# A change to a kernel

A Trainium2 kernel in Tile for eight cores. Each change is traced through the code before it is run; then its result is given, and at the end why.

## The inputs

From the reference program:

~~~python
kernel_name = 'mk_vit_tower_d1_tok_img512_r4_fbbe28'
~~~

The reference program's inputs, by name, type and shape, before any split over the cores:

~~~text
x: bfloat16 [8, 1, 128, 128]
L0_tok_W1_w: bfloat16 [128, 256]
L0_tok_W1_b: bfloat16 [128]
L0_tok_W1_sw: bfloat16 [128, 256]
L0_tok_W1_sb: bfloat16 [128]
L0_tok_W2_w: bfloat16 [128, 256]
L0_tok_W2_b: bfloat16 [128]
L0_tok_W2_sw: bfloat16 [128, 256]
L0_tok_W2_sb: bfloat16 [128]
L0_tok_W3_w: bfloat16 [128, 128]
L0_tok_W3_b: bfloat16 [128]
L0_tok_eps_in1: bfloat16 [256]
L0_tok_eps_out1: bfloat16 [128]
L0_tok_eps_in2: bfloat16 [256]
L0_tok_eps_out2: bfloat16 [128]
L0_attn_Wqkv: bfloat16 [384, 128]
L0_attn_bqkv: bfloat16 [384]
L0_attn_Wproj: bfloat16 [128, 128]
L0_attn_bproj: bfloat16 [128]
L0_ffn_ln_g: bfloat16 [128]
L0_ffn_ln_b: bfloat16 [128]
L0_ffn_wg_group: bfloat16 [128, 4]
L0_ffn_wg_inner: bfloat16 [4, 128, 8]
L0_ffn_W1: bfloat16 [4, 8, 128, 512]
L0_ffn_b1: bfloat16 [4, 8, 512]
L0_ffn_W2: bfloat16 [4, 8, 512, 128]
L0_ffn_b2: bfloat16 [4, 8, 128]
L0_ffn_gln_g: bfloat16 [4, 128]
L0_ffn_gln_b: bfloat16 [4, 128]
~~~

## The kernel

This version passes the check below.

~~~python
import math
import ml_dtypes
import numpy as np
from concourse import bass, mybir
BF = mybir.dt.bfloat16
F32 = mybir.dt.float32
A = mybir.ActivationFunctionType
OP = mybir.AluOpType
AX = mybir.AxisListType
EPS = 1e-5
EPS2 = EPS * EPS / (1 + EPS)
def input_shard_spec():
    g = ("core_a", "core_b")
    return {
        "x": (("core_a", "core_b", "hbm"), None, None, None),
        "L0_ffn_W1": (g, "hbm", None, None),
        "L0_ffn_W2": (g, "hbm", None, None),
        "L0_ffn_b1": (g, "hbm", None),
        "L0_ffn_b2": (g, "hbm", None),
    }
def _hilo(a):
    hi = a.astype(ml_dtypes.bfloat16)
    lo = (a - hi.astype(np.float64)).astype(ml_dtypes.bfloat16)
    return hi, lo
def _split3(v):
    p = []
    for _ in range(3):
        p.append(float(ml_dtypes.bfloat16(v - sum(p))))
    return p
def _order():
    return np.arange(64).reshape(16, 2, 2).transpose(1, 0, 2).reshape(64)
def _consts():
    bf = ml_dtypes.bfloat16
    pos = np.arange(64, dtype=np.float64)[:, None]
    div = np.exp(np.arange(0, 128, 2, dtype=np.float64) * (-math.log(10000.0) / 128))
    pe = np.stack([np.sin(pos * div), np.cos(pos * div)], -1).reshape(64, 128)
    pe = pe[_order()]
    h1, l1 = _hilo((pe - pe.mean(1, keepdims=True)).T)
    h2, l2 = _hilo(pe)
    c1 = np.concatenate([h1, l1, np.concatenate([h2, l2], 0)], 1).astype(bf)
    fr = 1.0 / 10000.0 ** (np.arange(0, 16, 2, dtype=np.float64) / 16)
    th = np.outer(_order().astype(np.float64), fr)
    idx = (np.arange(128) % 16) // 2
    m0 = np.arange(128) % 32 < 16
    cf = np.zeros((128, 131), np.float32)
    cf[:, 0:64] = np.cos(th)[:, idx].T
    cf[:, 64:128] = np.sin(th)[:, idx].T
    cf[:, 128] = 0.25 * m0
    cf[:, 129] = 0.25 * ~m0
    cf[:, 130] = 1.0
    return c1, cf
def kernel(tc, ins, outs):
    nc = tc.nc
    T, V, S, G, SP = nc.tensor, nc.vector, nc.scalar, nc.gpsimd, nc.sync
    out = outs[0]
    c1_d, cf_d = [nc.inline_tensor(a, name=n) for a, n in zip(_consts(), ("c1", "cf"))]
    i_ = lambda n: ins["L0_" + n]
    col = lambda d: d.rearrange("(c p) -> p c", p=128)
    with (
        tc.manual_schedule(),
        tc.sbuf_pool(name="sb", bufs=1) as pool,
        tc.psum_pool(name="ps", bufs=1) as pp,
    ):
        def sb(shape, dt, name):
            return pool.tile(shape, dt, name=name)
        def mm(o, l, r, start=True, stop=True, **k):
            return T.matmul(o, l, r, start=start, stop=stop, **k)
        bc = lambda ap, n: ap.to_broadcast([128, n])
        zall = sb([128, 2, 8, 32], BF, "zall")
        wall = nc.dram_tensor("wall", [32, 2, 8, 32], BF)
        recs = [sb([128, 2, 8, 32], BF, f"rec{e}") for e in range(4)]
        every = [sb([128, 256], BF, f"every{h}") for h in range(2)]
        hct_ = pp.tile([128, 512], F32, name="hct")
        res_ = pp.tile([128, 512], F32, name="res")
        hct, res = hct_[:, 0:64], res_[0:64, 0:128]
        def bank(pl, name, tag, bufs):
            return pl.tile([128, 512], F32, name=name, tag=tag, bufs=bufs)
        xt = sb([8, 8, 256], BF, "xt")
        cc1 = sb([128, 640], BF, "cc1")
        cen, eye = cc1[:, 0:128], cc1[:, 128:256]
        cf = sb([128, 131], F32, "cf")
        w1 = sb([128, 256], BF, "w1")
        w2 = sb([128, 256], BF, "w2")
        sw1 = sb([128, 256], BF, "sw1")
        sw2 = sb([128, 256], BF, "sw2")
        eps = sb([128, 6], BF, "eps")
        bb = sb([128, 2], BF, "bb")
        sbb = sb([128, 2], BF, "sbb")
        w3 = sb([128, 128], BF, "w3")
        wqkv = sb([128, 3, 128], BF, "wqkv")
        wproj = sb([128, 128], BF, "wproj")
        bcols = sb([128, 5], BF, "bcols")
        wgi = sb([128, 4, 8], BF, "wgi")
        wgg = sb([128, 4], BF, "wgg")
        lng = sb([128, 2], BF, "lng")
        glng = sb([128, 4], BF, "glng")
        glnb = sb([128, 128], BF, "glnb")
        fw1 = sb([128, 4, 512], BF, "fw1")
        fw2 = sb([128, 4, 4, 128], BF, "fw2")
        fb1 = sb([128, 4, 4], BF, "fb1")
        fb2 = sb([128, 4], BF, "fb2")
        S.preload_act_table_set("abs_reciprocal_sqrt_and_small")
        onesb = sb([128, 128], BF, "onesb")
        V.memset(onesb[:], 1.0)
        G.dma_start(out=eps[:, 2:4], in_=col(i_("tok_eps_in2")))
        G.affine_select(
            out=eye, in_=onesb[:], pattern=[[-1, 128]], compare_op=OP.is_equal, fill=0.0, base=0, channel_multiplier=1
        )
        for k in range(2):
            G.dma_start(out=sbb[:, k : k + 1], in_=col(i_(f"tok_W{k + 1}_sb")))
            G.dma_start(out=bb[:, k : k + 1], in_=col(i_(f"tok_W{k + 1}_b")))
        G.dma_start(out=cc1[:, 384:640], in_=c1_d[:, :])
        G.dma_start(out=cf[:], in_=cf_d[:, :])
        ld = lambda o, i: SP.dma_start(out=o, in_=i)
        ld(eps[:, 4:5], col(i_("tok_eps_out1")))
        ld(eps[:, 5:6], col(i_("tok_eps_out2")))
        ld(eps[:, 0:2], col(i_("tok_eps_in1")))
        ld(xt[:].rearrange("b a (r c) -> b (a r) c", c=16), ins["x"][0, 0].rearrange("h (b c) -> b h c", c=16))
        ld(w1[:], i_("tok_W1_w")[:, :])
        ld(sw1[:], i_("tok_W1_sw")[:, :])
        ld(w2[:], i_("tok_W2_w")[:, :])
        ld(sw2[:], i_("tok_W2_sw")[:, :])
        ld(w3[:], i_("tok_W3_w")[:, :])
        ld(wqkv[:, 0:2, :], i_("attn_Wqkv")[0:256, :].rearrange("(t p) c -> p t c", p=128))
        ld(bcols[:, 1:4], col(i_("attn_bqkv")))
        ld(bcols[:, 0:1], col(i_("tok_W3_b")))
        ld(wqkv[:, 2, :], i_("attn_Wqkv")[256:384, :])
        ld(wproj[:], i_("attn_Wproj")[:, :])
        ld(bcols[:, 4:5], col(i_("attn_bproj")))
        ld(lng[:, 0:1], col(i_("ffn_ln_g")))
        ld(lng[:, 1:2], col(i_("ffn_ln_b")))
        ld(wgi[:], i_("ffn_wg_inner").rearrange("g d e -> d g e"))
        ld(wgg[:], i_("ffn_wg_group")[:, :])
        ld(fw1[:], i_("ffn_W1").rearrange("a b d h -> d (a b) h"))
        ld(fb1[:], i_("ffn_b1").rearrange("a b (p c) -> p (a b) c", c=4))
        ld(fw2[:], i_("ffn_W2").rearrange("a b (p c) d -> p (a b) c d", c=4))
        ld(fb2[:], i_("ffn_b2").rearrange("a b d -> d (a b)"))
        ld(glng[:], i_("ffn_gln_g").rearrange("g d -> d g"))
        V.memset(glnb[:], 0.0)
        ld(glnb[32:36, :], i_("ffn_gln_b")[:, :])
        pid = SP.partition_id()
        epsc = sb([128, 1], F32, "epsc")
        V.memset(epsc[:], 2.0**-60)
        epsw = sb([128, 2, 128], BF, "epsw")
        epsr = sb([128, 2], BF, "epsr")
        V.memset(epsw[:], 0.0)
        V.memset(epsr[:], 0.0)
        for k in (3, 2, 1):
            for n, v in enumerate((EPS, EPS2)):
                V.memset(epsw[0:k, n, :], _split3(v)[k - 1])
                V.memset(epsr[0:k, 1 - n : 2 - n], _split3(v)[k - 1])
        onef = sb([128, 128], BF, "onef")
        V.memset(onef[:], 1.0)
        onesd = sb([128, 128], BF, "onesd")
        V.memset(onesd[:], 1.0 / 128)
        browb = sb([64, 40], F32, "browb")
        G.memset(browb[:], 0.0)
        G.memset(browb[:, 36:40], -1e30)
        gwall = sb([128, 40], F32, "gwall")
        wt = sb([128, 128], BF, "wt")
        fr = sb([128, 128], BF, "fr")
        wtT = sb([128, 128], BF, "wtT")
        bhi, blo = sb([128, 128], BF, "bhi"), sb([128, 128], BF, "blo")
        G.memset(gwall[:], 0.0)
        vblk = sb([128, 640], BF, "vblk")
        oblk = sb([128, 640], BF, "oblk")
        G.memset(vblk[:], 0.0)
        G.memset(oblk[:], 0.0)
        def blk(tl, s2):
            v = tl[s2 * 64 : s2 * 64 + 64, :].rearrange("p (a x) -> p a x", x=320)[:, :, s2 * 32 : s2 * 32 + 288]
            return v.rearrange("p a (t y) -> p a t y", y=144)[:, :, :, 0:16]
        V.tensor_scalar(out=cen, in0=eye, scalar1=-1.0 / 128, scalar2=None, op0=OP.add)
        e2 = eye.rearrange("p (i two) -> p i two", two=2)
        p2 = cc1[:, 256:384].rearrange("p (i two) -> p i two", two=2)
        V.tensor_scalar(out=p2[:, :, 0], in0=e2[:, :, 1], scalar1=-1.0, scalar2=None, op0=OP.mult)
        V.tensor_copy(p2[:, :, 1], e2[:, :, 0])
        neye = sb([128, 128], BF, "neye")
        S.activation(neye[:], eye, A.Copy, scale=-1.0)
        eye2 = sb([128, 64], BF, "eye2")
        eyef = sb([128, 128], F32, "eyef")
        S.activation(eyef[:], eye, A.Copy)
        dms = []
        def dm(n):
            for _ in range(n):
                mm(res_[:, 128:256], eye, eye, start=not dms, skip_group_check=True)
                dms.append(1)
        pxy_cm = tc.psum_pool(name="pxy", bufs=1)
        pxy = pxy_cm.__enter__()
        pair = lambda n: pxy.tile([128, 2, 512], F32, name=n, tag="xy")
        pa_cm = tc.psum_pool(name="pa", bufs=1)
        pa = pa_cm.__enter__()
        dm(19)
        ab = sb([128, 6], F32, "ab")
        fe = sb([128, 6], F32, "fe")
        V.scalar_tensor_tensor(out=ab[:], in0=eps[:], scalar=-1.0, in1=eps[:], op0=OP.mult, op1=OP.max)
        S.activation(ab[:], ab[:], A.Abs_reciprocal_sqrt, bias=epsc[:])
        S.preload_act_table_set("mish")
        px = pair("px")[:, 0, 0:128].rearrange("p (c t) -> p c t", c=2)
        for c in range(2):
            for k in range(8):
                mm(
                    px[:, c, :].rearrange("p (h k b j) -> p k b h j", h=2, k=8, b=2)[:, k],
                    xt[:, k, c * 128 : (c + 1) * 128], eye[:8, :8].rearrange("p (b h j) -> p b h j", b=2, h=2),
                )
        xT = sb([128, 2, 64], BF, "xT")
        V.tensor_tensor(out=fe[:], in0=ab[:], in1=eps[:], op=OP.mult)
        deo = sb([128, 2, 128], BF, "deo")
        for j in range(2):
            V.tensor_scalar(out=deo[:, j, :], in0=eye, scalar1=fe[:, 4 + j : 5 + j], scalar2=None, op0=OP.mult)
        V.tensor_copy(xT[:], px)
        xe = sb([128, 2, 2, 64], BF, "xe")
        def scale_x(j):
            V.tensor_tensor(
                out=xe[:, j], in0=px, in1=fe[:, 2 * j : 2 * j + 2].unsqueeze(2).to_broadcast([128, 2, 64]), op=OP.mult
            )
        wT = sb([128, 2, 2, 2, 128], BF, "wT")
        wtile = lambda n: bank(pa, n, "w", 4)
        def tr(n, m, rh):
            d = wtile(n)[:, 0:256].rearrange("p (c h) -> p c h", c=2)
            for c in range(2):
                mm(d[:, c, :], m[:, c * 128 : (c + 1) * 128], rh)
            return d
        bn = sb([128, 2], F32, "bn")
        def bias(j):
            V.scalar_tensor_tensor(
                out=bn[:, j : j + 1], in0=sbb[:, j : j + 1], scalar=fe[:, 4 + j : 5 + j], in1=bb[:, j : j + 1],
                op0=OP.mult, op1=OP.add,
            )
        def linear(j, k, g_):
            for c in range(2):
                mm(g_, wT[:, j, k, c, :], (xe[:, j] if k else xT)[:, c, :], start=k + c == 0, stop=k + c == 2)
        d0 = tr("pw0", w1, eye)
        S.activation(wT[:, 0, 0], d0, A.Copy)
        scale_x(0)
        bias(0)
        d1 = tr("psw0", sw1, deo[:, 0, :])
        V.tensor_copy(wT[:, 0, 1], d1)
        d2 = tr("pw1", w2, eye)
        S.activation(wT[:, 1, 0], d2, A.Copy)
        scale_x(1)
        dm(1)
        d3 = tr("psw1", sw2, deo[:, 1, :])
        S.activation(wT[:, 1, 1], d3, A.Copy)
        pg0 = wtile("pg0")[:, 0:64]
        linear(0, 0, pg0)
        linear(0, 1, pg0)
        p3 = wtile("p3")
        mm(p3[:, 0:256], w3[:], cc1[:, 0:256])
        gate = sb([128, 64], F32, "gate")
        S.activation(gate[:], pg0, A.Mish, bias=bn[:, 0:1])
        bias(1)
        w3T = sb([128, 2, 128], BF, "w3T")
        S.activation(w3T[:].rearrange("p a b -> p (a b)"), p3[:, 0:256], A.Copy)
        pg1 = wtile("pg1")[:, 0:64]
        linear(1, 0, pg1)
        linear(1, 1, pg1)
        wqT = sb([128, 5, 128], BF, "wqT")
        pq = [wtile(f"pq{t}") for t in range(2)]
        for t in (1, 0):
            mm(pq[t][:, 0:256], wqkv[:, t, :], cc1[:, 128:384])
        S.activation(wqT[:, 2:4, :].rearrange("p a b -> p (a b)"), pq[1][:, 0:256], A.Copy)
        S.preload_act_table_set("abs_reciprocal_sqrt_and_small")
        xi = sb([128, 64], BF, "xi")
        V.scalar_tensor_tensor(out=xi[:], in0=pg1, scalar=bn[:, 1:2], in1=gate[:], op0=OP.add, op1=OP.mult)
        mm(hct, eye, cc1[:, 384:448], stop=False)
        mm(hct, eye, cc1[:, 448:512], start=False, stop=False)
        pb = wtile("pb")[:, 0:6].rearrange("p (b a) -> p b a", a=2)
        for ty in range(2):
            w = cc1[:, 128 + ty * 128 : 256 + ty * 128]
            for b in range(3):
                mm(pb[:, b, ty : ty + 1], w, bcols[:, 1 + b // 2 : 2 + b // 2])
        mm(hct, cen, bc(bcols[:, 0:1], 64), start=False, stop=False)
        mm(hct, w3T[:, 0, :], xi[:], start=False)
        V.tensor_copy(wqT[:, 0:2, :].rearrange("p a b -> p (a b)"), pq[0][:, 0:256])
        pv = wtile("pv")[:, 0:64]
        mm(pv, epsw[:, 0, :], onef[:, 0:64], stop=False)
        pbm = sb([128, 3, 2], F32, "pbm")
        V.tensor_tensor(out=pbm[:], in0=pb, in1=cf[:, 128:131].unsqueeze(2).to_broadcast([128, 3, 2]), op=OP.mult)
        hs = sb([128, 64], BF, "hs")
        V.tensor_copy(hs[:], hct)
        sq = sb([128, 64], BF, "sq")
        V.tensor_tensor(out=sq[:], in0=hs[:], in1=hs[:], op=OP.mult)
        par = sb([128, 2, 64], BF, "par")
        G.tensor_copy(par[:], cf[:, 128:130].unsqueeze(2).to_broadcast([128, 2, 64]))
        rb = sb([128, 3, 64], BF, "rb")
        rbt = sb([128, 3, 2, 64], F32, "rbt")
        G.tensor_tensor(
            out=rbt[:], in0=cf[:, 0:128].rearrange("p (k c) -> p k c", k=2).unsqueeze(1).to_broadcast([128, 3, 2, 64]),
            in1=pbm[:].unsqueeze(3).to_broadcast([128, 3, 2, 64]), op=OP.mult,
        )
        G.tensor_tensor(out=rb[:], in0=rbt[:, :, 0, :], in1=rbt[:, :, 1, :], op=OP.add)
        G.tensor_tensor(out=eye2[:], in0=eye[:, 0:64], in1=eye[:, 64:128], op=OP.add)
        for s2 in range(2):
            G.memset(blk(oblk, s2), 1.0)
        for t in (wt, wtT, fr, bhi, blo):
            G.memset(t[:], 0.0)
        pqk = [wtile(n)[:, 0:128].rearrange("p (b t) -> p b t", b=2) for n in ("pqq", "pqk")]
        for qk in (0, 1):
            for ty in range(2):
                mm(pqk[qk][:, ty, :], wqT[:, 2 * qk + ty, :], hs[:])
        mm(pv, onesd[:], sq[:], start=False)
        pvp = pair("pvp")
        mm(pvp[:, 0, 0:128], wqkv[:, 2, :], eye)
        mm(pvp[:, 1, 0:256], wproj[:], cc1[:, 0:256])
        dm(16)
        rsm = sb([128, 64], F32, "rsm")
        S.activation(rsm[:], pv, A.Abs_reciprocal_sqrt)
        wpT = sb([128, 2, 128], BF, "wpT")
        S.activation(wqT[:, 4, :], pvp[:, 0, 0:128], A.Copy)
        S.activation(wpT[:].rearrange("p a b -> p (a b)"), pvp[:, 1, 0:256], A.Copy)
        S.preload_act_table_set("natural_log_exp_and_others")
        rt = sb([128, 2, 2, 64], F32, "rt")
        cs = cf[:, 0:128].rearrange("p (a b) -> p a b", a=2)
        rot = sb([128, 2, 64], F32, "rot")
        for qk in (0, 1):
            V.tensor_tensor(out=rt[:, qk], in0=pqk[qk], in1=cs, op=OP.mult)
        for qk in (0, 1):
            V.tensor_tensor(out=rot[:, qk, :], in0=rt[:, qk, 0, :], in1=rt[:, qk, 1, :], op=OP.add)
        kr = sb([128, 64], BF, "kr")
        qr = sb([128, 64], BF, "qr")
        qm = sb([128, 2, 64], BF, "qm")
        for qk, t in enumerate((qr, kr)):
            V.tensor_tensor(out=t[:], in0=rot[:, qk, :], in1=rsm[:], op=OP.mult)
        V.tensor_tensor(out=qm[:], in0=qr[:].unsqueeze(1).to_broadcast([128, 2, 64]), in1=par[:], op=OP.mult)
        aT = sb([128, 2, 64], BF, "aT")
        V.tensor_tensor(
            out=aT[:], in0=hs[:].unsqueeze(1).to_broadcast([128, 2, 64]),
            in1=rsm[:].unsqueeze(1).to_broadcast([128, 2, 64]), op=OP.mult,
        )
        pa_cm.__exit__(None, None, None)
        pb_cm = tc.psum_pool(name="pb", bufs=1, reuse_waits="tile")
        pbp = pb_cm.__enter__()
        PS = pbp.tile([128, 4, 512], F32, name="PS")
        PT = pair("PT")
        qs = [rb[:, 0:2, :].rearrange("p a b -> p (a b)"), qm[:].rearrange("p a b -> p (a b)")]
        ks = [rb[:, 2, :], kr[:]]
        pn = lambda s: PS[:, s, 0:64]
        pt = lambda s: PT[(s % 2) * 64 : (s % 2) * 64 + 64, s // 2, 0:128]
        rows = lambda s: slice(32 * s, 32 * s + 32)
        terms = ((0, 0), (0, 1), (1, 1), (1, 0))
        for n, (a, b) in enumerate(terms):
            for s in range(4):
                mm(pn(s), qs[a][rows(s), :], ks[b][rows(s), :], start=n == 0, stop=n == 3, tile_position=(32 * s, 0))
        mx = sb([128, 4], BF, "mx")
        V.reduce_max(out=mx[:], in_=PS[:, :, 0:64], axis=AX.X)
        for n, (a, b) in enumerate(terms):
            for s in range(4):
                mm(
                    pt(s), ks[b][rows(s), :], qs[a][rows(s), :], start=n == 0, stop=False,
                    tile_position=(32 * s, 64 * (s % 2)),
                )
        pvv = hct_[:, 128:256]
        mm(pvv, aT[:].rearrange("p a b -> p (a b)"), wqT[:, 4, :], start=False, skip_group_check=True)
        dm(2)
        for s in range(4):
            mm(pt(s), mx[:, s : s + 1].to_broadcast([128, 64]), neye[:], start=False, tile_position=(0, 64 * (s % 2)))
        for s2 in range(2):
            src = pvv[s2 * 64 : s2 * 64 + 64, :].rearrange("p (a x t d) -> p a x t d", a=2, x=2, t=2)[:, :, s2]
            V.tensor_copy(blk(vblk, s2), src)
        pT = sb([128, 2, 2, 64], BF, "pT")
        S.activation(pT[:].rearrange("p a t q -> p a (t q)"), PT[:, :, 0:128], A.Exp)
        S.preload_act_table_set("abs_reciprocal_sqrt_and_small")
        mm(res, eye2[:], cc1[:, 512:640], stop=False)
        for b in (0, 4):
            mm(res, bc(bcols[:, b : b + 1], 64), eye, start=False, stop=False)
        pb_cm.__exit__(None, None, None)
        pd_cm = tc.psum_pool(name="pd", bufs=1, reuse_waits="tile")
        pd = pd_cm.__enter__()
        pz, po, pbr = bank(pd, "pz", "z", 1)[:, 0:64], bank(pd, "po", "o", 1)[:, 0:64], bank(pd, "pbr", "b", 1)[0:64, 0:32]
        pv2 = bank(pd, "pv2", "v", 1)[:, 0:64]
        for o, bl in ((pz, oblk), (po, vblk)):
            for j in range(4):
                mm(o, bl[:, j * 128 : (j + 1) * 128], pT[:, j // 2, j % 2, :], start=j == 0, stop=j == 3)
        gsc = sb([128, 1], F32, "gsc")
        V.tensor_scalar(out=gsc[:], in0=lng[:, 0:1], scalar1=(1 + EPS) ** -0.5, scalar2=None, op0=OP.mult)
        V.tensor_copy(gwall[:, 32:36], wgg[:])
        V.tensor_scalar(
            out=gwall[:, 0:32], in0=wgi[:].rearrange("p a b -> p (a b)"), scalar1=gsc[:], scalar2=None, op0=OP.mult
        )
        rz = sb([128, 64], F32, "rz")
        V.reciprocal(out=rz[:], in_=pz)
        oT = sb([128, 64], BF, "oT")
        V.tensor_tensor(out=oT[:], in0=po, in1=rz[:], op=OP.mult)
        mm(hct, cen, bc(bcols[:, 4:5], 64), start=False, stop=False, skip_group_check=True)
        mm(hct, wpT[:, 0, :], bc(bcols[:, 3:4], 64), start=False, stop=False, skip_group_check=True)
        mm(res, bc(bcols[:, 3:4], 64), wpT[:, 1, :], start=False, stop=False)
        mm(res, xi[:], w3T[:, 1, :], start=False, stop=False)
        mm(pbr, bc(lng[:, 1:2], 64), wgi[:].rearrange("p a b -> p (a b)"))
        pvn = pair("pvn")[0:64, 0, 0:2]
        mm(pv2, epsw[:, 1, :], onef[:, 0:64], stop=False)
        mm(pvn, onef[:, 0:64], epsr[:], stop=False)
        S.activation(browb[:, 0:32], pbr, A.Copy)
        dm(4)
        mm(hct, wpT[:, 0, :], oT[:], start=False, skip_group_check=True)
        mm(res, oT[:], wpT[:, 1, :], start=False)
        sq2 = sb([128, 64], BF, "sq2")
        S.activation(sq2[:], hct, A.Square)
        hs2 = sb([128, 64], F32, "hs2")
        V.tensor_copy(hs2[:], hct)
        hg = sb([128, 64], F32, "hg")
        V.tensor_scalar(out=hg[:], in0=hct, scalar1=gsc[:], scalar2=None, op0=OP.mult)
        dm(3)
        mm(pv2, onesd[:], sq2[:], start=False)
        mm(pvn, sq2[:], onesd[:, 0:2], start=False)
        r2 = sb([128, 64], F32, "r2")
        rn = sb([64, 2], F32, "rn")
        S.activation(r2[:], pv2, A.Abs_reciprocal_sqrt)
        S.activation(rn[:], pvn, A.Abs_reciprocal_sqrt)
        base = sb([64, 128], F32, "base")
        S.activation(base[:], res, A.Copy)
        S.preload_act_table_set("natural_log_exp_and_others")
        pd_cm.__exit__(None, None, None)
        pxy_cm.__exit__(None, None, None)
        pc_cm = tc.psum_pool(name="pc", bufs=1, reuse_waits="tile")
        pc = pc_cm.__enter__()
        hbank = lambda n: bank(pc, n, "h", 3)
        ybank = lambda n: bank(pc, n, "y", 3)
        first = [hbank(f"ph0{c}")[:] for c in range(3)] + [hct_[:]]
        plr = ybank("plr")[0:64, 0:40]
        mm(plr, hs2[:], gwall[:])
        pb1 = ybank("pb1")[:, 0:16]
        pfr = ybank("pfr")[0:64, 0:128]
        mm(pfr, hs2[:], eyef[:])
        zT = sb([128, 64], BF, "zT")
        pieces = ((0, 16), (16, 32), (32, 64))
        for lo, hi in ((0, 16), (16, 64)):
            V.tensor_tensor(out=zT[:, lo:hi], in0=hg[:, lo:hi], in1=r2[:, lo:hi], op=OP.mult)
        G.tensor_copy(sb([128, 2], F32, "fence0")[:], bcols[:, 1:3])
        with tc.collective(
            replica_groups=[list(range(8))],
            shared_outs=[zall[:], wall[:, :, :, :], ] + [r[:] for r in recs + every],
            sems=11,
        ) as cc:
            lnbf = sb([128, 1], F32, "lnbf")
            zb = sb([128, 64], BF, "zb")
            for n, (lo, hi) in enumerate(pieces):
                part = zall[:, lo // 32, :, lo % 32 : lo % 32 + hi - lo]
                inc = cc.remote_dma_broadcast_einops(part, zT[:, lo:hi], remote_sem=cc.sems[n], local_sem=cc.sems[10], repeat="R p f -> S p R f")
                cc.wait_inc(cc.sems[n], inc, acquire=[part])
            G.tensor_copy(bhi[0:64, :], base[:])
            G.tensor_tensor(out=blo[0:64, :], in0=base[:], in1=bhi[0:64, :], op=OP.subtract)
            G.tensor_copy(lnbf[:], lng[:, 1:2])
            G.tensor_scalar(out=zb[:], in0=zT[:], scalar1=lnbf[:], scalar2=None, op0=OP.add)
            lg = sb([64, 5, 8], F32, "lg")
            lgf = lg[:].rearrange("p a b -> p (a b)")
            V.scalar_tensor_tensor(
                out=lgf[:, 0:32], in0=plr[:, 0:32], scalar=rn[:, 0:1], in1=browb[:, 0:32], op0=OP.mult, op1=OP.add
            )
            V.scalar_tensor_tensor(
                out=lgf[:, 32:40], in0=plr[:, 32:40], scalar=rn[:, 1:2], in1=browb[:, 32:40], op0=OP.mult, op1=OP.add
            )
            w1v = fw1[:].rearrange("p e (h c) -> p e c h", c=4)
            for e in range(4):
                for c in range(4):
                    mm(pb1[:, e * 4 + c : e * 4 + c + 1], w1v[:, e, c, :], lng[:, 1:2])
            dm(2)
            m8 = sb([64, 5, 8], F32, "m8")
            for i in range(5):
                V.max(out=m8[:, i, :], in_=lg[:, i, :])
            dl = sb([64, 45], F32, "dl")
            V.tensor_tensor(
                out=dl[:, 0:40].rearrange("p (a b) -> p a b", a=5), in0=lg[:], in1=m8[:, :, 0:1].to_broadcast([64, 5, 8]),
                op=OP.subtract,
            )
            V.tensor_tensor(out=dl[:, 40:45], in0=m8[:, :, 1], in1=m8[:, :, 0], op=OP.subtract)
            ex = sb([64, 45], F32, "ex")
            S.activation(ex[:], dl[:], A.Exp)
            fb1f = sb([128, 4, 4], F32, "fb1f")
            V.tensor_tensor(out=fb1f[:], in0=pb1.rearrange("p (e c) -> p e c", e=4), in1=fb1[:], op=OP.add)
            mk = sb([64, 5, 8], F32, "mk")
            V.tensor_tensor(out=mk[:], in0=lg[:], in1=m8[:, :, 1:2].to_broadcast([64, 5, 8]), op=OP.is_ge)
            fb2f = sb([128, 4], F32, "fb2f")
            V.tensor_copy(fb2f[:], fb2[:])
            glngf = sb([128, 4], F32, "glngf")
            V.tensor_copy(glngf[:], glng[:])
            sm = sb([64, 5], F32, "sm")
            V.tensor_scalar(out=sm[:], in0=ex[:, 40:45], scalar1=1.0, scalar2=None, op0=OP.add)
            V.tensor_tensor(out=mk[:], in0=ex[:, 0:40].rearrange("p (a b) -> p a b", a=5), in1=mk[:], op=OP.mult)
            V.reciprocal(out=sm[:], in_=sm[:])
            V.tensor_tensor(out=wt[0:64, 0:40].rearrange("p (a b) -> p a b", a=5), in0=mk[:], in1=sm[:].unsqueeze(2).to_broadcast([64, 5, 8]), op=OP.mult)
            zf = zall[:].rearrange("p h a b -> p (h a b)")
            iwb = sb([128, 4, 512], BF, "iwb")
            hb = [[sb([128, 512], BF, f"h{e}_{c}") for c in range(4)] for e in range(4)]
            ys = {}
            ses = []
            nh = [4]
            def hnext(n):
                nh[0] += 1
                b = {4: hct_, 0: res_}.get(nh[0] % 5)
                return (hbank(n) if b is None else b)[:]
            def up_mm(ph, e, c):
                mm(ph, w1v[:, e, c, :], zf)
            def up_act(ph, e, c, on_act):
                if on_act:
                    S.activation(hb[e][c][:], ph, A.Relu, bias=fb1f[:, e, c : c + 1])
                else:
                    V.tensor_scalar(
                        out=hb[e][c][:], in0=ph, scalar1=fb1f[:, e, c : c + 1], scalar2=0.0, op0=OP.add, op1=OP.max
                    )
            def up(e, c, on_act):
                ph = hnext(f"ph{e}{c}")
                up_mm(ph, e, c)
                up_act(ph, e, c, on_act)
            def down(e, cs, half=None):
                if e not in ys:
                    if e < 2:
                        ys[e] = [(ybank(f"py{e}")[:], 0, 512)]
                    else:
                        ys[e] = [(ybank(f"py{e}{h}")[:, 0:256], 256 * h, 256 * h + 256) for h in range(2)]
                for y, lo, hi in ys[e] if half is None else ys[e][half : half + 1]:
                    for c in cs:
                        mm(y, fw2[:, e, c, :], hb[e][c][:, lo:hi], start=c == 0, stop=c == 3)
            def send(e):
                se = sb([128, 2, 8, 32], BF, f"se{e}")
                ses.append(se)
                for h, (y, lo, hi) in enumerate(ys[e]):
                    V.scalar_tensor_tensor(
                        out=se[:].rearrange("p h a b -> p (h a b)")[:, lo:hi], in0=y, scalar=fb2f[:, e : e + 1],
                        in1=iwb[:, e, lo:hi], op0=OP.add, op1=OP.mult,
                    )
                    if e == 3:
                        inc = cc.remote_dma_broadcast_einops(
                            recs[e][:, h], se[:, h], remote_sem=cc.sems[6 + h], local_sem=cc.sems[10], rearrange="R p S f -> S p R f"
                        )
                        cc.wait_inc(cc.sems[6 + h], inc, acquire=[recs[e][:, h]])
                if e < 3:
                    inc = cc.remote_dma_broadcast_einops(
                        recs[e][:], se[:], remote_sem=cc.sems[4 + e // 2], local_sem=cc.sems[10], rearrange="R p h S f -> S p h R f"
                    )
                    if e == 0:
                        return inc
                    first_inc = (inc0, [recs[0][:]]) if e == 1 else (0, [])
                    cc.wait_inc(cc.sems[4 + e // 2], inc + first_inc[0], acquire=first_inc[1] + [recs[e][:]])
            for lo, hi in pieces:
                for c in range(2):
                    mm(
                        first[c].rearrange("p (h r t) -> p h r t", h=2, r=8)[:, lo // 32, :, lo % 32 : lo % 32 + hi - lo],
                        w1v[:, 0, c, :], zall[:, lo // 32, :, lo % 32 : lo % 32 + hi - lo],
                    )
            for c in range(2, 4):
                up_mm(first[c], 0, c)
            for c in range(2):
                up_act(first[c], 0, c, True)
            ph10 = hnext("ph10")
            up_mm(ph10, 1, 0)
            pwt = ybank("pwt")[:, 0:64]
            mm(pwt, wt[:], eye[:, :64])
            up_act(first[2], 0, 2, False)
            V.tensor_copy(wtT[:, 0:64], pwt)
            inc = cc.remote_dma_broadcast_einops(
                wall[:, :, :, :], wtT[0:32, 0:64].rearrange("p (h f) -> p h f", h=2), remote_sem=cc.sems[3], local_sem=cc.sems[10],
                repeat="R p h f -> S p h R f",
            )
            cc.wait_inc(cc.sems[3], inc, acquire=[wall[:, :, :, :]])
            for e in range(4):
                SP.dma_start(
                    out=iwb[:, e, :],
                    in_=wall[bass.ds(pid * 4 + e, 1), :, :, :].rearrange("e h r t -> e (h r t)").to_broadcast([128, 512]),
                )
            up_act(first[3], 0, 3, False)
            up_act(ph10, 1, 0, True)
            down(0, [0])
            for c in range(1, 4):
                up(1, c, c != 2)
                down(0, [c])
                if c == 1:
                    S.activation(fr[0:64, :], pfr, A.Copy, scale=rn[:, 1:2])
            up(2, 0, False)
            for c in range(1, 4):
                down(1, [c - 1])
                up(2, c, True)
            down(1, [3])
            inc0 = send(0)
            up(3, 0, True)
            down(2, [0], 0)
            send(1)
            up(3, 1, False)
            up(3, 2, True)
            up(3, 3, True)
            S.preload_act_table_set("abs_reciprocal_sqrt_and_small")
            down(2, range(1, 4), 0)
            down(2, range(4), 1)
            send(2)
            for h in range(2):
                down(3, range(4), h)
            send(3)
            halves = range(2)
            tok = lambda t, h: t[:, :, 32 * h : 32 * h + 32]
            py = [hbank(f"pyc{h}")[:, 0:128].rearrange("p (g t) -> p g t", g=4) for h in halves]
            pv3 = [ybank(f"pv3{h}")[:, 0:128].rearrange("p (g t) -> p g t", g=4) for h in halves]
            pgb = hbank("pgb")[:, 0:256].rearrange("p (g t) -> p g t", g=4)
            gwb = sb([128, 4, 64], F32, "gwb")
            for g in range(4):
                mm(pgb[:, g, :], eye[:, 32 + g : 33 + g].to_broadcast([128, 128]), wtT[:, 0:64])
            for g in range(4):
                S.activation(gwb[:, g, :], pgb[:, g, :], A.Copy, scale=glngf[:, g : g + 1])
            for h in halves:
                mm(pv3[h], epsw[:, 0, :], onef[:].rearrange("p (g t) -> p g t", g=4), stop=False)
                mm(py[h], cen, zb[:, 32 * h : 32 * h + 32].unsqueeze(1).to_broadcast([128, 4, 32]), stop=False)
            sq3 = sb([128, 4, 64], BF, "sq3")
            yg = sb([128, 4, 64], BF, "yg")
            r3 = sb([128, 4, 64], BF, "r3")
            tg = sb([128, 2, 4, 32], BF, "tg")
            def add(e, h):
                for r in range(2):
                    mm(py[h], cen, recs[e][:, h, r::2, :], start=False, stop=e == 3 and r == 1)
            for e in range(3):
                for h in halves:
                    add(e, h)
            for h in halves:
                add(3, h)
                S.activation(tok(sq3, h), py[h], A.Square)
                V.tensor_tensor(out=tok(yg, h), in0=py[h], in1=tok(gwb, h), op=OP.mult)
            for h in halves:
                mm(pv3[h], onesd[:], tok(sq3, h), start=False)
                S.activation(tok(r3, h), pv3[h], A.Abs_reciprocal_sqrt)
            pf = [hct_[0:32, 0:128], res_[32:64, 0:128]]
            mine = lambda t, h: t[:, 32 * h : 32 * h + 32]
            for n, (l, r) in enumerate(((eye, bhi), (eye, blo), (eye, fr), (wtT, glnb))):
                for h in halves:
                    mm(pf[h], mine(l, h), r[:], start=n == 0, stop=False, tile_position=(0, 32 * h))
            for h in halves:
                V.tensor_tensor(out=tg[:, h], in0=tok(yg, h), in1=tok(r3, h), op=OP.mult)
            fin = [sb([64, 128], BF, f"fin{h}") for h in halves]
            for h in halves:
                rows = slice(32 * h, 32 * h + 32)
                for g in range(4):
                    mm(pf[h], tg[:, h, g, :], eye, start=False, stop=g == 3, tile_position=(0, 32 * h))
                if h == 0:
                    S.activation(fin[h][rows, :], pf[h], A.Copy)
                else:
                    V.tensor_copy(fin[h][rows, :], pf[h])
                inc = cc.remote_dma_broadcast_einops(
                    every[h][:], fin[h][rows, :], remote_sem=cc.sems[8 + h], local_sem=cc.sems[10], repeat="R (q j) f -> S (R q) (j f)",
                    sizes={"j": 2},
                )
                cc.wait_inc(cc.sems[8 + h], inc, acquire=[every[h][:]])
            cc.wait_inc(
                cc.sems[10], len(cc.triggers) * nc.gpsimd.remote_dma_broadcast_local_sem_inc,
                acquire_for_writing=[zT[:], wtT[:]] + [t[:] for t in ses + fin], block_collective=True,
            )
            flat = out[:, :, :].flatten().rearrange("(p f) -> p f", p=128)
            for h in halves:
                SP.dma_start(out=flat[:, 256 * h : 256 * h + 256], in_=every[h][:])
        pc_cm.__exit__(None, None, None)
~~~

## The check

Each version is built for the chip and then run in the instruction-level simulator with its race detector on. The run must end, and the outputs must be finite and agree with the reference within bounds. A version can fail by a data race, a semaphore race, a deadlock, NaN or inf, wrong values, a read of memory that it has not written, or a refusal by the build. The simulator fills memory that was never written with NaN and refuses most reads of bytes that still belong to an earlier tile. Tile gives a tile its slot at its first write; tiles of one tag take their slots in the order in which the code first writes them, while other ready work may be reordered; a deadlock over slots is found when the kernel is built.

## Change 1, to the kernel above

~~~diff
--- before.py
+++ after.py
@@ -260,6 +260,8 @@
             mm(pq[t][:, 0:256], wqkv[:, t, :], cc1[:, 128:384])
         S.activation(wqT[:, 2:4, :].rearrange("p a b -> p (a b)"), pq[1][:, 0:256], A.Copy)
         S.preload_act_table_set("abs_reciprocal_sqrt_and_small")
+        seen = sb([128, 3], F32, "seen")
+        V.tensor_tensor(out=seen[:, 0:1], in0=gate[:, 0:1], in1=bn[:, 1:2], op=OP.add)
         xi = sb([128, 64], BF, "xi")
         V.scalar_tensor_tensor(out=xi[:], in0=pg1, scalar=bn[:, 1:2], in1=gate[:], op0=OP.add, op1=OP.mult)
         mm(hct, eye, cc1[:, 384:448], stop=False)
@@ -278,10 +280,11 @@
         V.tensor_tensor(out=pbm[:], in0=pb, in1=cf[:, 128:131].unsqueeze(2).to_broadcast([128, 3, 2]), op=OP.mult)
         hs = sb([128, 64], BF, "hs")
         V.tensor_copy(hs[:], hct)
+        par = sb([128, 2, 64], BF, "par")
+        G.tensor_copy(par[:], cf[:, 128:130].unsqueeze(2).to_broadcast([128, 2, 64]))
         sq = sb([128, 64], BF, "sq")
         V.tensor_tensor(out=sq[:], in0=hs[:], in1=hs[:], op=OP.mult)
-        par = sb([128, 2, 64], BF, "par")
-        G.tensor_copy(par[:], cf[:, 128:130].unsqueeze(2).to_broadcast([128, 2, 64]))
+        V.tensor_copy(seen[:, 1:2], par[:, 0, 0:1])
         rb = sb([128, 3, 64], BF, "rb")
         rbt = sb([128, 3, 2, 64], F32, "rbt")
         G.tensor_tensor(
@@ -379,6 +382,7 @@
         )
         rz = sb([128, 64], F32, "rz")
         V.reciprocal(out=rz[:], in_=pz)
+        V.tensor_copy(seen[:, 2:3], po[:, 0:1])
         oT = sb([128, 64], BF, "oT")
         V.tensor_tensor(out=oT[:], in0=po, in1=rz[:], op=OP.mult)
         mm(hct, cen, bc(bcols[:, 4:5], 64), start=False, stop=False, skip_group_check=True)
@@ -387,21 +391,32 @@
         mm(res, xi[:], w3T[:, 1, :], start=False, stop=False)
         mm(pbr, bc(lng[:, 1:2], 64), wgi[:].rearrange("p a b -> p (a b)"))
         pvn = pair("pvn")[0:64, 0, 0:2]
+        pb1 = res_[:, 256:272]
+        w1v = fw1[:].rearrange("p e (h c) -> p e c h", c=4)
+        b1q = [(e, c) for e in range(4) for c in range(4)]
+        def b1mm(n):
+            for _ in range(n):
+                e, c = b1q.pop(0)
+                mm(pb1[:, e * 4 + c : e * 4 + c + 1], w1v[:, e, c, :], lng[:, 1:2], start=False, skip_group_check=True)
         mm(pv2, epsw[:, 1, :], onef[:, 0:64], stop=False)
         mm(pvn, onef[:, 0:64], epsr[:], stop=False)
         S.activation(browb[:, 0:32], pbr, A.Copy)
         dm(4)
+        b1mm(4)
         mm(hct, wpT[:, 0, :], oT[:], start=False, skip_group_check=True)
         mm(res, oT[:], wpT[:, 1, :], start=False)
         sq2 = sb([128, 64], BF, "sq2")
         S.activation(sq2[:], hct, A.Square)
+        hg = sb([128, 64], F32, "hg")
+        V.tensor_scalar(out=hg[:], in0=hct, scalar1=gsc[:], scalar2=None, op0=OP.mult)
         hs2 = sb([128, 64], F32, "hs2")
         V.tensor_copy(hs2[:], hct)
-        hg = sb([128, 64], F32, "hg")
-        V.tensor_scalar(out=hg[:], in0=hct, scalar1=gsc[:], scalar2=None, op0=OP.mult)
         dm(3)
+        b1mm(3)
         mm(pv2, onesd[:], sq2[:], start=False)
         mm(pvn, sq2[:], onesd[:, 0:2], start=False)
+        b1mm(5)
+        b1mm(4)
         r2 = sb([128, 64], F32, "r2")
         rn = sb([64, 2], F32, "rn")
         S.activation(r2[:], pv2, A.Abs_reciprocal_sqrt)
@@ -418,7 +433,6 @@
         first = [hbank(f"ph0{c}")[:] for c in range(3)] + [hct_[:]]
         plr = ybank("plr")[0:64, 0:40]
         mm(plr, hs2[:], gwall[:])
-        pb1 = ybank("pb1")[:, 0:16]
         pfr = ybank("pfr")[0:64, 0:128]
         mm(pfr, hs2[:], eyef[:])
         zT = sb([128, 64], BF, "zT")
@@ -449,14 +463,11 @@
             V.scalar_tensor_tensor(
                 out=lgf[:, 32:40], in0=plr[:, 32:40], scalar=rn[:, 1:2], in1=browb[:, 32:40], op0=OP.mult, op1=OP.add
             )
-            w1v = fw1[:].rearrange("p e (h c) -> p e c h", c=4)
-            for e in range(4):
-                for c in range(4):
-                    mm(pb1[:, e * 4 + c : e * 4 + c + 1], w1v[:, e, c, :], lng[:, 1:2])
-            dm(2)
             m8 = sb([64, 5, 8], F32, "m8")
             for i in range(5):
                 V.max(out=m8[:, i, :], in_=lg[:, i, :])
+            fb1f = sb([128, 4, 4], F32, "fb1f")
+            V.tensor_tensor(out=fb1f[:], in0=pb1.rearrange("p (e c) -> p e c", e=4), in1=fb1[:], op=OP.add)
             dl = sb([64, 45], F32, "dl")
             V.tensor_tensor(
                 out=dl[:, 0:40].rearrange("p (a b) -> p a b", a=5), in0=lg[:], in1=m8[:, :, 0:1].to_broadcast([64, 5, 8]),
@@ -465,8 +476,6 @@
             V.tensor_tensor(out=dl[:, 40:45], in0=m8[:, :, 1], in1=m8[:, :, 0], op=OP.subtract)
             ex = sb([64, 45], F32, "ex")
             S.activation(ex[:], dl[:], A.Exp)
-            fb1f = sb([128, 4, 4], F32, "fb1f")
-            V.tensor_tensor(out=fb1f[:], in0=pb1.rearrange("p (e c) -> p e c", e=4), in1=fb1[:], op=OP.add)
             mk = sb([64, 5, 8], F32, "mk")
             V.tensor_tensor(out=mk[:], in0=lg[:], in1=m8[:, :, 1:2].to_broadcast([64, 5, 8]), op=OP.is_ge)
             fb2f = sb([128, 4], F32, "fb2f")
@@ -543,6 +552,7 @@
                 up_act(first[c], 0, c, True)
             ph10 = hnext("ph10")
             up_mm(ph10, 1, 0)
+            down(0, [0])
             pwt = ybank("pwt")[:, 0:64]
             mm(pwt, wt[:], eye[:, :64])
             up_act(first[2], 0, 2, False)
@@ -559,7 +569,6 @@
                 )
             up_act(first[3], 0, 3, False)
             up_act(ph10, 1, 0, True)
-            down(0, [0])
             for c in range(1, 4):
                 up(1, c, c != 2)
                 down(0, [c])
~~~

### Trace

1. Hunks in order.
 - (a) New SBUF tile `seen` [128,3] F32; a VectorE add of `gate[:, 0:1]` and `bn[:, 1:2]` into column 0.
 - (b) `par` and its GpSimd copy move above `sq`; VectorE copies `par[:, 0, 0:1]` into `seen` column 1.
 - (c) VectorE copies `po[:, 0:1]` (PSUM, tag "o") into `seen` column 2.
 - (d) `pb1` becomes `res_[:, 256:272]`; `w1v` moves up; `b1q` and `b1mm` issue the sixteen one-column matmuls with `start=False, skip_group_check=True` in lots of 4, 3, 5, 4; `hg` and `hs2` swap.
 - (e) `ybank("pb1")` goes, so tag "y" (3 slots) has one tile fewer.
 - (f) The old matmul loop and `dm(2)` go; `fb1f` moves above `dl`.
 - (g) `down(0, [0])` moves above `pwt`, so `py0` is first written before `pwt`.

2. Hunk (a). `gate` is written whole by `S.activation(gate[:], pg0, A.Mish, bias=bn[:, 0:1])`, and column 1 of `bn` by `bias(1)`, which precedes it on VectorE. Both are F32 in SBUF, all 128 partitions, starting at partition 0. Does the new wait close a cycle? The Mish activation needs `pg0` and `bn[:, 0:1]`, both earlier in the code. `xi` needs the same `gate` anyway. Nothing reads `seen`, so its values cannot reach an output.

3. Hunk (b). `par` is created and written by GpSimd before the copy that reads it, and its only input is `cf`. The GpSimd instructions in front of it are loads, memsets and the `affine_select`; none needs a later VectorE result. `rbt`, which needs `pbm` from VectorE, comes after `par` on GpSimd. The write of BF into an F32 SBUF column is a plain cast. The later read in `qm` is untouched.

4. Hunk (c). `po` is complete after `for j in range(4)` with `stop=j == 3`. The copy has one PSUM input and goes to SBUF, legal on VectorE. `oT` reads the same bytes next on the same engine. The bank of tag "o" has no other user in that span.

5. Hunk (d), the main question: with `start=False`, do the sixteen columns overwrite or add to something? The Trainium skill's PSUM page says a matmul without the first flag adds where the written bit is set and overwrites where it is clear, and that a first-flag matmul clears the whole 2 KiB bank, but only on the 32-partition quadrants it writes.
 `res = res_[0:64, 0:128]`, so `mm(res, eye2[:], cc1[:, 512:640], stop=False)` clears quadrants 0 and 1 only. Quadrants 2 and 3 remain as a suspicion, because `pb1` spans 128 partitions.

6. Who cleared quadrants 2 and 3? `dm` writes `res_[:, 128:256]` from `eye`, 128 output partitions, with `start=not dms`. At the first trip of `dm(19)` the list is empty, so start is True and all four quadrants of the bank are cleared. Every later `dm` has start False and sets bits only in columns 128 to 255. The `res` matmuls set bits in columns 0 to 127. No line before the first `b1mm` names columns 256 to 271 of `res_`, which has its own bank in pool "ps" with `bufs=1`. So the bits there are clear in all four quadrants, and each column is written once: overwrite, no NaN from unwritten memory.

7. Does `b1mm` hurt the open `res` group? It starts no group, so it clears nothing. It sets bits only in its own column. The first lot falls between `mm(res, xi[:], ...)` and `mm(res, oT[:], ...)`, both start False, and columns 0 to 127 keep their bits. The next `start=True` in this bank is the one of `ph10`, checked in step 10.

8. Count: `b1q` has 4*4 = 16 pairs; 4+3+5+4 = 16, so `pop(0)` never meets an empty list and none is left. First trip (0,0) writes column 256; a middle trip, n = 7, is (1,3), column 263; the last is (3,3), column 271. Operands: `w1v[:, e, c, :]` is [128,128] BF, `lng[:, 1:2]` [128,1] BF. `fw1` is loaded by `ld(fw1[:], ...)` and `lng` by `ld(lng[:, 1:2], ...)`, far above. `w1v` is defined in the function's scope before `up_mm` uses it.

9. Bank sharing between engines: after the last `b1mm`, ScalarE reads `res` into `base`, and VectorE reads `pb1` for `fb1f`. These are two engines on one bank, and the PSUM page warns that even two reads collide. Both go through tile `res_`, and Tile orders any pair of two engines on one bank within a tensor. `base` stands before `fb1f`, so VectorE waits for ScalarE there. ScalarE's `base` needs no VectorE work that comes later. TensorE writes of `b1mm` precede both. The removed `dm(2)` took no needed wait with it; it only wrote columns 128 to 255, which nothing reads.

10. When is `res_` reused? `nh = [4]`, so the first `hnext("ph10")` gives 5 % 5 = 0, that is `res_`. `up_mm(ph10, 1, 0)` overwrites the whole bank, `pb1` included. `fb1f` has been issued on VectorE well above, within the collective block, and the dependency on the tile makes the matmul wait. `fb1f` itself needs only the `b1mm` results, `fb1`, and VectorE's earlier logits, so no cycle. It is also written before `up_act(first[0], ...)` uses it as bias.

11. The swap of `hg` and `hs2`: both only read `hct`, and `hg` needs `gsc`, written earlier. `plr` reads `hs2` afterwards. Closed.

12. Hunks (e) and (g): tag "y" in order of first write is `plr`, `pfr`, `py0`, `pwt`, `py1`, `py20`, `py21`, `py30`, `py31`, `pv30`, `pv31`. With three slots:
 - `plr` 0, `pfr` 1, `py0` 2.
 - `pwt` takes 0; the two `lgf` instructions that read `plr` come earlier.
 - `py1` finds one free; `pfr` is last read by the `fr` activation at c == 1 of `up(1, c)`, before the first `down(1, ...)`.
 - `py20` finds one free; `py0` is read by `send(0)`, before `down(2, [0], 0)`.
 - `py21` finds one free; `pwt` was read by the `wtT` copy.
 - `py30` finds one after `send(1)`; `py31` and `pv30` find theirs after `send(2)`; `pv31` after `send(3)`.
 Every release stands before the write that needs it. Is anything in `send(0)` waiting on `down(2)`? It needs `py0`, `fb2f` and `iwb`, the last from `wall` and `pwt`, all earlier. No cycle.

13. `down(0, [0])` reads `hb[0][0]`, written whole by `up_act(first[0], 0, 0, True)` just before `hnext("ph10")`. It opens `py0` with `c == 0`; the trips c = 1, 2, 3 stay in the loop and c = 3 stops the group. `pwt` and `ph10` lie in other banks, so their starts clear none of its bits. TensorE now waits for that Relu before `pwt`; the Relu needs `first[0]`, which needs the z broadcast of all cores. `zT` is sent without regard to `pwt`, so no core waits on another's later step. Semaphores of the collective keep their increments and waits.

14. Space: `seen` is twelve bytes a partition and PSUM loses nothing; "pc" still has 3+3 banks beside `hct_` and `res_`.

15. Weighing: no step ended in a fault. The riskiest access is the `start=False` write of `pb1` on partitions 64 to 127, closed by `start=not dms` in the first `dm`. The second is the reuse of `res_` by `ph10`, closed by the tracked read in `fb1f`. The forecast is that the version passes.

Verdict before the run: it passes the check (chance of passing: 91 in 100).

### Result

The version passed the check.

## Why change 1 passed

A near version deadlocked:

~~~text
concourse.bass_interp.DeadlockException: Deadlock detected!
Core 0, ins I-532, BassTilePoolBoundary (release boundary of pool pxy) from kernel.py::428 deadlocked waiting for instruction I-573, InstTensorTensor from kernel.py::470 to complete in instruction I-532
Core 0, ins I-532, BassTilePoolBoundary (release boundary of pool pxy) from kernel.py::428 deadlocked waiting for instruction I-891, BassTileRelease from test.py::544 to start in instruction I-532
Core 0, ins I-533, BassTilePoolBoundary (alloc boundary of pool pc) from kernel.py::430 deadlocked waiting for instruction I-532, BassTilePoolBoundary (release boundary of pool pxy) from kernel.py::428 to start in instruction I-533
[cut]
~~~

From that version to this one:

~~~diff
--- before.py
+++ after.py
@@ -391,6 +391,6 @@
         mm(res, xi[:], w3T[:, 1, :], start=False, stop=False)
         mm(pbr, bc(lng[:, 1:2], 64), wgi[:].rearrange("p a b -> p (a b)"))
-        pvnt = pair("pvn")
-        pvn, pb1 = pvnt[0:64, 0, 0:2], pvnt[:, 1, 0:16]
+        pvn = pair("pvn")[0:64, 0, 0:2]
+        pb1 = res_[:, 256:272]
         w1v = fw1[:].rearrange("p e (h c) -> p e c h", c=4)
         b1q = [(e, c) for e in range(4) for c in range(4)]
@@ -398,5 +398,5 @@
             for _ in range(n):
                 e, c = b1q.pop(0)
-                mm(pb1[:, e * 4 + c : e * 4 + c + 1], w1v[:, e, c, :], lng[:, 1:2])
+                mm(pb1[:, e * 4 + c : e * 4 + c + 1], w1v[:, e, c, :], lng[:, 1:2], start=False, skip_group_check=True)
         mm(pv2, epsw[:, 1, :], onef[:, 0:64], stop=False)
         mm(pvn, onef[:, 0:64], epsr[:], stop=False)
~~~

The easiest break is the lifetime of `pb1`. It is written before the boundary where `pxy` closes and `pc` opens, but `fb1f` reads it after that boundary. The line `pb1 = res_[:, 256:272]` puts it in pool "ps", which no boundary in this span closes.

In the near version it was `pvnt[:, 1, 0:16]`, a tile of `pxy`. The message shows the rule: I-532, the release of `pxy`, waits for I-573, an InstTensorTensor, and I-533, the allocation of `pc`, waits for I-532. I-573 stands at line 470 in the message, and that line is the `fb1f` instruction: the hunk of change 1 that begins at new line 463 puts it there, and the two versions have equal line counts. From the code, `fb1f` follows on VectorE the two `lgf` instructions that read `plr`, a tile of `pc`. So the release waits for `fb1f`, `fb1f` for `plr`, and `plr` for the release. The tail of the message is cut, so the link from `fb1f` to `plr` is read from the code.

The new home then needs the flag. `res` is an open sum in the same bank, and the PSUM page of the Trainium skill says a first-flag matmul clears the whole bank's bits on the quadrants it writes. `start=False` avoids that. The columns still overwrite, because the first `dm`, with `start=not dms`, cleared all four quadrants and nothing wrote columns 256 to 271 since. The default flag in `res_` was not run.

On a chip. No chip run of this version is shown, and a pass in the simulator leaves that open.

The trace in hindsight. The forecast was right. Steps 5 to 7 decided it for the flags: first `dm` on 128 partitions, later writes in columns 0 to 255 only, then sixteen columns written once. Step 6 names pool "ps" but no step asks whether the tile outlives the `pxy` boundary, the risk that the near version met.

Step 10 is false in "`fb1f` itself needs only the `b1mm` results, `fb1`, and VectorE's earlier logits": it also waits for ScalarE's `base`, as step 9 says; there is still no cycle.

For step 12, the recount of its eleven tiles agrees. The pass settles in the simulator the bits and the reuse of `res_`, and in the build the tag "y" order.

To carry over. When a PSUM result is computed earlier but still read later, check that its pool stays open past that read, since a later pool's allocation can wait on the release. If it moves into a bank with an open sum, check who last cleared the bits in every quadrant it writes.
